# A change to a kernel

A Trainium2 kernel in raw Bass. Each change is traced through the code before it is run; then its result is given, and at the end why.

## The inputs

From the reference program:

~~~python
kernel_name = 'mk_decoder_postln_d1_seqx_r4_4a61b1'
~~~

The reference program's inputs, by name, type and shape:

~~~text
x: float32 [8, 112, 1024]
ctx_4096: float32 [8, 375, 1024]
L0_attn_Wq: float32 [1024, 1024]
L0_attn_Wk: float32 [1024, 1024]
L0_attn_Wv: float32 [1024, 1024]
L0_attn_Wo: float32 [1024, 1024]
L0_ffn_weight: float32 [1024, 1024]
L0_ffn_bias: float32 [1024]
L0_ffn_lora_A: float32 [3, 16, 1024]
L0_ffn_lora_B: float32 [3, 1024, 16]
L0_ffn_lora_start_indices: int32 [4]
~~~

## The kernel

This version passes the check below. Parts that the changes do not touch are left out, as marked.

~~~python
from contextlib import ExitStack
import numpy as np
import concourse.bass as bass
from concourse import mybir
F32 = mybir.dt.float32
F32R = mybir.dt.float32r
I32 = mybir.dt.int32
ALU = mybir.AluOpType
ACT = mybir.ActivationFunctionType
AX = mybir.AxisListType
P = 128
B = 8
S = 112
D = 1024
KT = D // P
HD = 64
PAIRS = D // (2 * HD)
HB = B // 2
HT = HB * S
LK = 375
LKP = LK + 1
CR = 125
CC = LK // CR
R = 16
NA = 3
RA = NA * R
BIAS_ROW = RA
SECOND = 64
EPS = 1e-5
MASKED = -2e9
WARM_UP = 6
SCORE_SCALE = 1.0 / (2.0 * HD ** 0.5)
TILES = B * S // P
ROWS = 3
HALF = D // 2
CJ = 4
CK = KT // CJ
NB = 8
A0, X0, W0, S0, F0 = 0, 57344, 114688, 155648, 192000
BASE = 16512
GROUPS = ([(0, 0), (1, 0), (2, 0), (0, 1), (1, 1), (2, 1), (3, 0), (4, 0), (5, 0), (3, 1), (6, 0),
           (4, 1), (5, 1), (6, 1)]
          + [(0, 0), (1, 0), (2, 0), (0, 1), (1, 1), (2, 1)]
          + [(i, n) for i in range(3, TILES) for n in range(2)])
WO = 2 * TILES
TURNS = ["a0", "a1", "a2", "b0", "a3", "b1", "a4", "b2", "a5", "b3", "a6", "b4", "b5", "b6", "b7"]
AT_TURN = {name: q for q, name in enumerate(TURNS)}
def any_yet(n):
    return n > 0
def group_of(i, n, ffn):
    return next(g for g in range(WO * ffn, WO * ffn + WO) if GROUPS[g] == (i, n))
def pieces(b):
    t, out = b * S, []
    while t < b * S + S:
        i, r = divmod(t, P)
        n = min(P - r, b * S + S - t)
        out.append((i, r, t - b * S, n))
        t += n
    return out
def piece_in(b, which):
    return 16 * sum(len(pieces(c)) > which for c in range(b % ROWS, b + 1, ROWS))
def copies_of(i):
    return [(b, n) for b in range(B) for n, piece in enumerate(pieces(b)) if piece[0] == i]
def tokens_of(b):
    return slice(b * S, b * S + S)
def tile_of(i):
    return slice(i * P, i * P + P)
def segments(i):
    t, out = i * P, []
    while t < i * P + P:
        b, s = divmod(t, S)
        n = min(S - s, i * P + P - t)
        out.append((b, s, t - i * P, n))
        t += n
    return out
def build(nc, x_feat, x_tok, qkv_w, wo_w, ffn_w, ctx_feat, ctx_tok, starts, rotary, causal,
          identity, route, out):
    st = ExitStack()
    with st:
        def at(name, shape, where, dt=F32):
            return nc.alloc_sbuf_tensor_at(name, shape, dt, offset=BASE + where)
        def sem(name):
            return st.enter_context(nc.semaphore(name))
        x1_rows = nc.dram_tensor("x1_rows", [B * S, D], F32, kind="Internal").ap()
# ... lines 85 to 100 left out
        prob_t = [at(f"prob_t{i}", [S, HB, S], S0 + 29184 + 1792 * i) for i in range(4)]
        half_w = [[at(f"wo{n}", [P, NB, 2, HALF], where, F32R) for n, where in enumerate((W0, X0))],
                  [at(f"ffn{n}", [P, NB, 2, HALF], where, F32R) for n, where in enumerate((W0, X0))]]
        wo_raw = [at(f"wo_raw{q}", [P, HALF], F0 + 2048 * q) for q in range(NB)]
        half_raw = [at(f"half_raw{n}", [P, NB, 2, HALF], where) for n, where in enumerate((W0, X0))]
# ... lines 106 to 122 left out
        def small(name, shape, dt=F32):
            size = 4
            for n in shape[1:]:
                size *= n
            spot[0] += -size % 32 + size
            return at(name, shape, spot[0] - (-size % 32 + size), dt)
# ... lines 129 to 146 left out
        bank = [st.enter_context(nc.psum_tensor(f"bank{i}", [P, 512], F32)) for i in range(8)]
        PROD = bank[0:2]
        TURN = bank[2:4]
        SCORE = bank[4:6]
        HEADS = bank[6]
        GROUP = [bank[0], bank[7], bank[1]] + [bank[g % 2] for g in range(2 * WO - 3)]
        MIX = [bank[5], bank[7]]
        CSCORE = bank[4]
        CTURN = bank[6]
# ... lines 156 to 169 left out
        heads_done, heads_rounded = sem("heads_done"), sem("heads_rounded")
        heads_rest = sem("heads_rest")
        routed, power_set = sem("routed"), sem("power_set")
        wo_in = [sem(f"wo_in{q}") for q in range(2 * NB)]
# ... lines 174 to 199 left out
        block = st.enter_context(nc.Block())
        last_s, last_p = PAIRS - 1, PAIRS - 2
        def weight(of, n, k, part):
            q, kk = 4 * (k // 4), k % 4
            return half_w[of][n][:, q:q + 4, part, kk * P:kk * P + P]
        @block.sync
        def _(sp):
# ... lines 207 to 216 left out
            sp.dma_start(w_raw[2][:, :, :], qkv_w[1, 2]).then_inc(w_in[2], 16)
            for s in range(2, PAIRS):
                for w in range(2):
                    sp.wait_ge(w_mixed, 2 * (s - 2) + w + 1)
# ... lines 221 to 223 left out
            def load_wo(n, q):
                kh, j = divmod(q, 4)
                to = wo_raw[q][:, :] if n == 0 else half_raw[1][:, q, 1, :]
                sp.dma_start(to.rearrange("p (k c) -> p k c", k=4),
                             wo_w[4 * n + j, :, 4 * kh:4 * kh + 4, :]).then_inc(wo_in[NB * n + q], 16)
            def load_x(i):
                if i >= 4:
                    sp.wait_ge(turned, 2 * AT_TURN[f"a{i - 4}"] + 2)
                    for b, n in copies_of(i - 4):
                        sp.wait_ge(row_in[n][b % ROWS], piece_in(b, n))
                for b, s, r, n in segments(i):
                    sp.dma_start(x_t[i % 4][r:r + n, :],
                                 x_tok[s:s + n, b, :, :].rearrange("s k f -> s (k f)")
                                 ).then_inc(x_t_in[i % 4], 16)
            def load_cf(m):
                b, j = divmod(m, CJ)
                if b:
                    sp.wait_ge(cscored, CJ * (b - 1) + j + 1)
                sp.dma_start(cf_raw[:, CK * j:CK * j + CK, :],
                             ctx_feat[b, j // 2, :, CK * (j % 2):CK * (j % 2) + CK, :]
                             ).then_inc(cf_in[j], 16)
            def load_ct(b):
                for c in range(CC):
                    if b:
                        sp.wait_ge(ct_used, CC * (b - 1) + c + 1)
                    sp.dma_start(ct[c][0:S, :], ctx_tok[b, 0:S, c, :]).then_inc(ct_in[c], 16)
                    sp.dma_start(ct[c][S:CR, :], ctx_tok[b, S:CR, c, :]).then_inc(ct_in[c], 16)
            def copy_row(b, which):
                if b >= ROWS:
                    sp.wait_ge(turned, 2 * AT_TURN[f"b{b - ROWS}"] + 2)
                i, r, s, n = pieces(b)[which]
                sp.wait_ge(x1_ready, i + 1)
                sp.dma_start(row[b % ROWS][s:s + n, :], x_t[i % 4][r:r + n, :]
                             ).then_inc(row_in[which][b % ROWS], 16)
            def load_ff(u):
                n, q = divmod(u, NB)
                kh, j = divmod(q, 4)
                sp.wait_ge(group_done, group_of(TILES - 1, n, 0) + 1)
                sp.dma_start(half_raw[n][:, q, 1, :].rearrange("p (k c) -> p k c", k=4),
                             ffn_w[1 + 4 * n + j, :, 4 * kh:4 * kh + 4, :]).then_inc(ff_in[u], 16)
            for q in range(NB):
                load_wo(0, q)
            sp.wait_ge(proj_done, 6 * PAIRS)
            for q in range(NB):
                load_wo(1, q)
            for m in range(4):
                load_cf(m)
            for i in range(4):
                sp.wait_ge(wo_rest, 2 * i + 2)
                load_x(i)
            sp.wait_ge(heads_done, 2 * PAIRS)
            load_ct(0)
            sp.dma_start(a_raw[:, :, :], ffn_w[0, :, 0:KT, :]).then_inc(a_in, 16)
            sp.dma_start(b_raw[:, :, :], ffn_w[1:KT + 1, :, KT, :].rearrange("j p c -> p j c")
                         ).then_inc(b_in, 16)
            def store_y(i):
                sp.wait_ge(y_ready, i + 1)
                sp.dma_start(out_rows[tile_of(i), :], y_t[i % 4][:, :]).then_inc(y_out[i % 4], 16)
# ... lines 282 to 341 left out
        def _(pe):
            def project_part(k, w, h, to):
                for a, b in ((w_hi[w], x_hi), (w_hi[w], x_lo), (w_lo[w], x_hi)):
                    last = pe.matmul(to[:, 0:HT], a[:, k, :], b[:, k, HT * h:HT * h + HT],
                                     start=(k == 0 and b is x_hi and a is w_hi[w]),
                                     stop=(k == KT - 1 and a is w_lo[w]))
                return last
            def project(w, h, to):
                for k in range(KT):
                    last = project_part(k, w, h, to)
                last.then_inc(proj_done, 1)
            def turn_v(s, h):
                pe.wait_ge(v_kept, 2 * s + h + 1)
                for b in range(HB):
                    last = pe.transpose(TURN[h][0:S, b * P:(b + 1) * P],
                                        v_feat[:, HB * h + b, :], ident[:, :])
                last.then_inc(v_turned, 1)
            def score(p, u, r):
                for b in range(HB):
                    for h in range(2):
                        rows = slice(HD * h, HD * h + HD)
                        last = pe.matmul(SCORE[h][0:S, b * S:(b + 1) * S],
                                         qk[u][0][rows, HB * r + b, :],
                                         qk[u][1][rows, HB * r + b, :], start=True, stop=True)
                        if b == HB - 1:
                            last.then_inc(scored, 1)
            def turn_prob(p, r):
                for h in range(2):
                    a = 2 * r + h
                    pe.wait_ge(normed, 4 * p + a + 1)
                    if r == 0 and (h == 0 or p == PAIRS - 1):
                        pe.wait_ge(v_tok_kept, 2 * p + 1)
                    elif r == 0:
# ... lines 375 to 383 left out
            def mix_heads(p, r):
                pe.wait_ge(prob_t_kept, 4 * p + 2 * r + 2)
                pe.wait_ge(v_tok_kept, 2 * p + r + 1)
                if any_yet(2 * p + r):
                    pe.wait_ge(heads_rest, 2 * p + r)
                for b in range(HB):
                    for h in range(2):
# ... lines 391 to 443 left out
            turn_v(0, 0)
            for s in range(1, PAIRS - 1):
                step(s, s % 2)
            s, p = last_s, last_p
# ... lines 448 to 468 left out
            mix_heads(p, 0)
            turn_prob(p, 1)
            pe.wait_ge(v_kept, 2 * s + 1)
            project(1, 1, PROD[0])
            mix_heads(p, 1)
            pe.wait_ge(prob_t_kept, 4 * p + 3)
            turn_v(s, 0)
            pe.wait_ge(qk_kept, 4 * s + 3)
            for k in range(KT):
                if k == 2:
                    turn_prob(s, 0)
                last = project_part(k, 2, 1, PROD[1])
            last.then_inc(proj_done, 1)
            pe.wait_ge(qk_kept, 4 * s + 4)
            pe.wait_ge(masked, 4 * s + 2)
            score(s, 1, 1)
            mix_heads(s, 0)
            pe.wait_ge(prob_t_kept, 4 * s + 2)
            turn_v(s, 1)
            def part(of, i, n, k, to, ends=True):
                cols = tile_of(i)
                for a, w in ((act_hi, 0), (act_hi, 1), (act_lo, 0)):
                    last = pe.matmul(to[:, :], a[:, k, cols], weight(of, n, k, w),
                                     start=(k == 0 and a is act_hi and w == 0),
                                     stop=(ends and k == KT - 1 and a is act_lo))
                return last
            def wait_bank(g):
                before = 0 if g == 3 else g - 2
                if before < WO:
                    pe.wait_ge(wo_added, before + 1)
                else:
                    pe.wait_ge(y_kept, before - WO + 1)
            def wo(i, n):
                g = group_of(i, n, 0)
                wait_bank(g)
                pe.wait_ge(wo_rest, NB * (n + 1))
                for k in range(KT):
                    last = part(0, i, n, k, GROUP[g])
                last.then_inc(group_done, 1)
            def ffn(i, n):
                g = group_of(i, n, 1)
                wait_bank(g)
                pe.wait_ge(ff_rest, NB + NB * n)
                pe.wait_ge(turn_rest, 2 * AT_TURN[f"b{i + 1}"] + 2)
                for k in range(KT):
                    part(1, i, n, k, GROUP[g], ends=False)
                pe.wait_ge(b_rest, 1)
                pe.wait_ge(t_rest, 2 * i + 2)
                pe.matmul(GROUP[g][:, :], t_both[:, tile_of(i)], b_hi[:, 4 * n:4 * n + 4, :],
                          start=False, stop=False)
                pe.matmul(GROUP[g][:, :], t_both[:, tile_of(i)], b_lo[:, 4 * n:4 * n + 4, :],
                          start=False, stop=True).then_inc(group_done, 1)
            def turn_tile(i):
                q = AT_TURN[f"a{i}"]
                pe.wait_ge(x1_ready, i + 1)
                if q:
                    pe.wait_ge(turn_rest, 2 * q)
                for c in range(2):
                    for k in range(4):
                        f = (4 * c + k) * P
                        last = pe.transpose(TURN[c][:, k * P:k * P + P], x_t[i % 4][:, f:f + P],
                                            ident[:, :])
                    last.then_inc(turned, 1)
            def turn_row(b):
                q = AT_TURN[f"b{b}"]
                pe.wait_ge(x2_ready, b + 1)
                pe.wait_ge(turn_rest, 2 * q)
                for c in range(2):
                    for k in range(4):
                        f = (4 * c + k) * P
                        last = pe.transpose(TURN[c][:, k * S:k * S + S], row[b % ROWS][:, f:f + P],
                                            ident[0:S, 0:S])
                    last.then_inc(turned, 1)
            def cross_score(b):
                pe.wait_ge(turn_rest, 2 * AT_TURN[f"a{min(b, TILES - 1)}"] + 2)
                if b:
                    pe.wait_ge(cexped, b)
                for j in range(CJ):
                    pe.wait_ge(cf_rest, CJ * b + j + 1)
                    for k in range(CK * j, CK * j + CK):
                        for a, c in ((act_hi, cf_hi), (act_hi, cf_lo), (act_lo, cf_hi)):
                            last = pe.matmul(CSCORE[0:S, 0:LKP], a[:, k, tokens_of(b)], c[:, k, :],
                                             start=(k == 0 and a is act_hi and c is cf_hi),
                                             stop=(k == KT - 1 and a is act_lo))
                    last.then_inc(cscored, 1)
            def turn_cprob(b, low):
                pe.wait_ge(cexped, b + 1)
                if b:
                    pe.wait_ge(cprob_t_kept, b)
                if low:
                    pe.wait_ge(t_added, low)
                for c in range(CC):
                    last = pe.transpose(CTURN[0:CR, c * S:(c + 1) * S],
                                        cprob[:, c * CR:(c + 1) * CR], ident[0:S, 0:S])
                last.then_inc(cturned, 1)
            def cross_mix(b):
                pe.wait_ge(cprob_t_kept, b + 1)
                if b:
                    pe.wait_ge(cadded, 2 * b)
                else:
                    pe.wait_ge(wo_added, 2)
                for c in range(CC):
                    pe.wait_ge(ct_in[c], 32 * (b + 1))
                    for n in range(2):
                        last = pe.matmul(MIX[n][0:S, :], cprob_t[:, c, :],
                                         ct[c][:, HALF * n:HALF * n + HALF],
                                         start=(c == 0), stop=(c == CC - 1))
                    last.then_inc(ct_used, 1)
            def low_rank(i, turns):
                cols = tile_of(i)
                pe.wait_ge(a_rest, 1)
                pe.wait_ge(turn_rest, 2 * AT_TURN[f"b{i + 1}"] + 2)
                pe.wait_ge(cprob_t_kept, turns)
                if i:
                    pe.wait_ge(t_added, i)
                for k in range(KT):
                    if k == 0:
                        pe.matmul(CTURN[:, 0:P], a_both[:, k, :], act_hi[:, k, cols],
                                  start=True, stop=False)
                    pe.matmul(CTURN[0:SECOND, 0:P], a_both[:, k, 0:SECOND],
                              act_lo[:, k, cols], start=False, stop=False)
                    if k > 0:
                        last = pe.matmul(CTURN[:, 0:P], a_both[:, k, :], act_hi[:, k, cols],
                                         start=False, stop=(k == KT - 1))
                last.then_inc(t_done, 1)
            for k in range(KT):
                if k == 0:
                    pe.wait_ge(qk_kept, 4 * PAIRS)
                    pe.wait_ge(heads_rest, 2 * PAIRS - 2)
                if k in (0, 4):
                    pe.wait_ge(wo_rest, 4 + k)
                if k == 3:
                    turn_prob(s, 1)
                if k == 6:
                    mix_heads(s, 1)
                if k == 7:
                    pe.wait_ge(heads_rest, 2 * PAIRS - 1)
                for g in range(3):
                    if k == 0 and g == 2:
                        pe.wait_ge(v_kept, 2 * PAIRS)
                    last = part(0, g, 0, k, GROUP[g])
                    if k == KT - 1:
                        last.then_inc(group_done, 1)
            wo(0, 1)
            wo(1, 1)
            pe.wait_ge(heads_rest, 2 * PAIRS)
            wo(2, 1)
            turn_tile(0)
            wo(3, 0)
            turn_tile(1)
            cross_score(0)
            wo(4, 0)
            turn_cprob(0, 0)
            turn_tile(2)
            wo(5, 0)
            cross_mix(0)
            cross_score(1)
            wo(3, 1)
            turn_cprob(1, 0)
            turn_row(0)
            wo(6, 0)
            cross_mix(1)
            turn_tile(3)
            cross_score(2)
            wo(4, 1)
            turn_cprob(2, 0)
            turn_row(1)
            wo(5, 1)
            cross_mix(2)
            turn_tile(4)
            cross_score(3)
            wo(6, 1)
            turn_cprob(3, 0)
            turn_row(2)
            low_rank(0, 4)
            ffn(0, 0)
            cross_mix(3)
            turn_tile(5)
            cross_score(4)
            low_rank(1, 4)
            ffn(1, 0)
            turn_cprob(4, 2)
            turn_row(3)
            turn_tile(6)
            low_rank(2, 5)
            ffn(2, 0)
            cross_mix(4)
            cross_score(5)
            ffn(0, 1)
            turn_cprob(5, 3)
            turn_row(4)
            ffn(1, 1)
            cross_mix(5)
            cross_score(6)
            ffn(2, 1)
            turn_cprob(6, 3)
            turn_row(5)
            low_rank(3, 7)
            ffn(3, 0)
            cross_mix(6)
            cross_score(7)
            ffn(3, 1)
            turn_cprob(7, 4)
            turn_row(6)
            low_rank(4, 8)
            ffn(4, 0)
            cross_mix(7)
            ffn(4, 1)
            low_rank(5, 8)
            ffn(5, 0)
            turn_row(7)
            ffn(5, 1)
            low_rank(6, 8)
            ffn(6, 0)
            ffn(6, 1)
        @block.scalar
        def _(act):
            act.dma_start(turn[:, :], rotary).then_inc(const_in, 16)
            act.dma_start(ident[:, :], identity).then_inc(const_in, 16)
            act.dma_start(mask[:, :], causal).then_inc(const_in, 16)
            act.dma_start(route_c[:, :], route).then_inc(const_in, 16)
            act.dma_start(starts_i[:, :], starts).then_inc(const_in, 16)
            def round_w(s, w):
                if w < 2:
                    act.wait_ge(w_mixed, 2 * (s - 1) + w + 1)
                else:
                    act.wait_ge(w_in[2], 16 * s + 16)
                act.wait_ge(proj_done, 6 * (s - 1) + 2 * w + 2)
                src = w_mix if w < 2 else w_raw[2]
                act.activation(w_hi[w][:, :, :], src[:, :, :], ACT.Copy).then_inc(w_rounded, 1)
            def keep_v(s, h, done, frm):
                act.wait_ge(proj_done, done)
                if any_yet(2 * (s - 1) + h + 1):
                    act.wait_ge(v_turned, 2 * (s - 1) + h + 1)
                act.activation(v_feat[:, HB * h:HB * h + HB, :], frm[:, 0:HT],
                               ACT.Copy).then_inc(v_kept, 1)
            def keep_v_tok(s, h):
                act.wait_ge(v_turned, 2 * s + h + 1)
                act.activation(v_tok[:, HB * h:HB * h + HB, :], TURN[h][0:S, :],
                               ACT.Copy).then_inc(v_tok_kept, 1)
            def exponentials(p, r):
                for h in range(2):
                    a = 2 * r + h
                    act.wait_ge(shifted, 4 * p + a + 1)
                    for b in range(HB):
                        last = act.activation(prob[a][:, b, :], prob[a][:, b, :], ACT.Exp,
                                              bias=shift[:, a, b:b + 1], scale=SCORE_SCALE,
                                              accum_out=total[:, a, b:b + 1])
                    last.then_inc(exped, 1)
            def keep_prob_t(p, r):
                for h in range(2):
                    a = 2 * r + h
                    act.wait_ge(prob_turned, 4 * p + a + 1)
                    if any_yet(2 * (p - 1) + r + 1):
                        act.wait_ge(heads_done, 2 * (p - 1) + r + 1)
                    act.activation(prob_t[a][:, :, :], TURN[h][0:S, 0:HT],
                                   ACT.Copy).then_inc(prob_t_kept, 1)
            def round_heads(p, r):
                act.wait_ge(heads_done, 2 * p + r + 1)
                act.activation(act_hi[:, p, HT * r:HT * r + HT], HEADS[:, 0:HT],
                               ACT.Copy).then_inc(heads_rounded, 1)
# ... lines 730 to 744 left out
            def round_x(k):
                act.wait_ge(x_in[k], 16)
                act.activation(x_hi[:, k, :], x_raw[:, k, :], ACT.Copy).then_inc(x_rounded, 1)
# ... lines 748 to 761 left out
            keep_v_tok(0, 0)
            for s in range(1, PAIRS - 1):
                step(s)
            def round_wo(q):
                n, at_q = divmod(q, NB)
                act.wait_ge(wo_in[q], 16)
                act.wait_ge(proj_done, 6 * PAIRS - 2 + (0, 0, 0, 1, 1, 1, 2, 2)[at_q] if n == 0
                            else 6 * PAIRS)
                src = wo_raw[q][:, :] if n == 0 else half_raw[1][:, at_q, 1, :]
                act.activation(half_w[0][n][:, at_q, 0, :], src, ACT.Copy).then_inc(wo_rounded, 1)
# ... lines 772 to 798 left out
            for q in range(NB + 4, 2 * NB):
                round_wo(q)
            def round_cf(m):
                b, j = divmod(m, CJ)
                act.wait_ge(cf_in[j], 16 * b + 16)
                act.activation(cf_hi[:, CK * j:CK * j + CK, :], cf_raw[:, CK * j:CK * j + CK, :],
                               ACT.Copy).then_inc(cf_rounded, 1)
            def norm_x1(i):
                act.wait_ge(shift_set[0], i + 1)
                act.activation(x_t[i % 4][:, :], x_t[i % 4][:, :], ACT.Identity,
                               bias=norm[0][:, i, 5:6], scale=norm[0][:, i, 4:5]).then_inc(x1_ready, 1)
            def norm_x2(b):
                act.wait_ge(shift_set[1], b + 1)
                act.activation(row[b % ROWS][:, :], row[b % ROWS][:, :], ACT.Identity,
                               bias=norm[1][:, b, 5:6], scale=norm[1][:, b, 4:5]).then_inc(x2_ready, 1)
            def round_turned(name):
                q, i = AT_TURN[name], int(name[1:])
                cols, w = (tile_of(i), P) if name[0] == "a" else (tokens_of(i), S)
                for c in range(2):
                    act.wait_ge(turned, 2 * q + c + 1)
                    act.activation(act_hi[:, 4 * c:4 * c + 4, cols],
                                   TURN[c][:, 0:4 * w].rearrange("p (k s) -> p k s", k=4),
                                   ACT.Copy).then_inc(turn_rounded, 1)
            def cross_exp(b):
                act.wait_ge(cshifted, b + 1)
                if b:
                    act.wait_ge(cturned, b)
                act.activation(cprob[:, 0:LK], CSCORE[0:S, 0:LK], ACT.Exp,
                               bias=ctop[:, b, 1:2], accum_out=ctop[:, b, 2:3]).then_inc(cexped, 1)
            def keep_cprob_t(b):
                act.wait_ge(cturned, b + 1)
                if b:
                    act.wait_ge(ct_used, CC * b)
                act.activation(cprob_t[:, :, :], CTURN[0:CR, 0:CC * S],
                               ACT.Copy).then_inc(cprob_t_kept, 1)
            def round_ff(u):
                n, q = divmod(u, NB)
                if q // 4 == n:
                    act.wait_ge(ff_added, 4 * n + q % 4 + 1)
                else:
                    act.wait_ge(ff_in[u], 16)
                act.activation(half_w[1][n][:, q, 0, :], half_raw[n][:, q, 1, :],
                               ACT.Copy).then_inc(ff_rounded, 1)
            def round_low():
                act.wait_ge(a_in, 16)
                act.activation(a_both[:, :, 0:SECOND], a_raw[:, :, 0:SECOND],
                               ACT.Copy).then_inc(a_rounded, 1)
                act.wait_ge(b_in, 16)
                act.activation(b_hi[:, :, :], b_raw[:, :, :], ACT.Copy).then_inc(b_rounded, 1)
            def keep_t_part(i):
                act.wait_ge(t_done, i + 1)
                if i:
                    act.wait_ge(t_rest, 2 * i)
                act.activation(t_sum[:, :], CTURN[SECOND:SECOND + RA, 0:P],
                               ACT.Copy).then_inc(t_part_kept, 1)
            def keep_y(i, n):
                f = group_of(i, n, 1)
                act.wait_ge(group_done, f + 1)
                if n == 0 and i >= 4:
                    act.wait_ge(y_out[i % 4], 16)
                elif n == 0:
                    act.wait_ge(turned, 2 * AT_TURN[f"a{i + 3}"] + 2)
                    for b, which in copies_of(i + 3):
                        act.wait_ge(row_in[which][b % ROWS], piece_in(b, which))
                act.activation(y_t[i % 4][:, HALF * n:HALF * n + HALF], GROUP[f][:, :],
                               ACT.Copy).then_inc(y_kept, 1)
            def norm_y(i):
                act.wait_ge(shift_set[2], i + 1)
                act.activation(y_t[i % 4][:, :], y_t[i % 4][:, :], ACT.Identity,
                               bias=norm[2][:, i, 5:6], scale=norm[2][:, i, 4:5]).then_inc(y_ready, 1)
            for m in range(4):
                round_cf(m)
            norm_x1(0)
            round_turned("a0")
            norm_x1(1)
            round_low()
            round_turned("a1")
            norm_x1(2)
            cross_exp(0)
            for m in range(4, 8):
                round_cf(m)
            keep_cprob_t(0)
            round_turned("a2")
            norm_x2(0)
            cross_exp(1)
            for m in range(8, 12):
                round_cf(m)
            norm_x1(3)
            keep_cprob_t(1)
            round_turned("b0")
            round_turned("a3")
            norm_x2(1)
            cross_exp(2)
            for m in range(12, 16):
                round_cf(m)
            norm_x1(4)
            keep_cprob_t(2)
            round_turned("b1")
            for u in range(4):
                round_ff(u)
            norm_x1(5)
            round_turned("a4")
            norm_x2(2)
            cross_exp(3)
            for u in range(4, 8):
                round_ff(u)
            for m in range(16, 20):
                round_cf(m)
            keep_cprob_t(3)
            round_turned("b2")
            norm_x1(6)
            keep_t_part(0)
            keep_y(0, 0)
            round_turned("a5")
            norm_x2(3)
            keep_t_part(1)
            cross_exp(4)
            for m in range(20, 24):
                round_cf(m)
            keep_y(1, 0)
            keep_cprob_t(4)
            round_turned("b3")
            round_turned("a6")
            keep_t_part(2)
            for u in range(8, 12):
                round_ff(u)
            keep_y(2, 0)
            norm_x2(4)
            cross_exp(5)
            for u in range(12, 16):
                round_ff(u)
            for m in range(24, 28):
                round_cf(m)
            keep_y(0, 1)
            keep_cprob_t(5)
            round_turned("b4")
            norm_y(0)
            keep_y(1, 1)
            norm_x2(5)
            cross_exp(6)
            for m in range(28, 32):
                round_cf(m)
            norm_y(1)
            keep_y(2, 1)
            keep_cprob_t(6)
            round_turned("b5")
            keep_t_part(3)
            norm_y(2)
            keep_y(3, 0)
            norm_x2(6)
            cross_exp(7)
            keep_y(3, 1)
            keep_cprob_t(7)
            round_turned("b6")
            keep_t_part(4)
            norm_y(3)
            keep_y(4, 0)
            norm_x2(7)
            keep_y(4, 1)
            keep_t_part(5)
            norm_y(4)
            keep_y(5, 0)
            round_turned("b7")
            keep_y(5, 1)
            keep_t_part(6)
            norm_y(5)
            keep_y(6, 0)
            i = TILES - 1
            act.wait_ge(shift_set[2], i + 1)
            act.activation(y_t[i % 4][:, 0:HALF], y_t[i % 4][:, 0:HALF], ACT.Identity,
                           bias=norm[2][:, i, 5:6], scale=norm[2][:, i, 4:5]).then_inc(last_ready[0], 1)
        @block.vector
        def _(dve):
# ... lines 972 to 1003 left out
            def keep_qk(u, w, h, done, frm):
                dve.wait_ge(proj_done, done)
                dve.tensor_tensor(qk[u][w][:, HB * h:HB * h + HB, :],
                                  frm[:, 0:HT].rearrange("p (b s) -> p b s", b=HB),
                                  scale, ALU.mult).then_inc(qk_kept, 1)
# ... lines 1009 to 1038 left out
            def rest_heads(p, r):
                dve.wait_ge(heads_rounded, 2 * p + r + 1)
                dve.tensor_tensor(act_lo[:, p, HT * r:HT * r + HT], HEADS[:, 0:HT],
                                  act_hi[:, p, HT * r:HT * r + HT].bitcast(F32),
                                  ALU.subtract).then_inc(heads_rest, 1)
            def step(s, u):
                p = s - 1
# ... lines 1046 to 1057 left out
            for w in range(2):
                for h in range(2):
                    keep_qk(0, w, h, 2 * w + h + 1, (PROD, SCORE)[w][h])
            for s in range(1, PAIRS - 1):
                step(s, s % 2)
            s, p = last_s, last_p
# ... lines 1064 to 1080 left out
            def centre(which, i, width):
                v = norm[which][0:width, i, :]
                dve.wait_ge(aggr[which], i + 1)
                dve.tensor_scalar(v[:, 2:3], v[:, 1:2], EPS, None, ALU.add).then_inc(var_set[which], 1)
                dve.tensor_scalar(v[:, 3:4], v[:, 0:1], -1.0, None, ALU.mult).then_inc(var_set[which], 1)
            def add_wo(g):
                i, n = GROUPS[g]
                cols, slot = slice(HALF * n, HALF * n + HALF), i % 4
                if n == 0:
                    dve.wait_ge(x_t_in[slot], 32 if i < 4 else 64)
                dve.wait_ge(group_done, g + 1)
                dve.tensor_tensor(x_t[slot][:, cols], GROUP[g][:, :], x_t[slot][:, cols],
                                  ALU.add).then_inc(wo_added, 1)
                dve.wait_ge(wo_added, g + 1)
                dve.bn_stats(stats[:, slot, n, :], x_t[slot][:, cols]).then_inc(wo_stats, 1)
                if n == 1:
                    dve.wait_ge(wo_stats, g + 1)
                    dve.bn_aggr(norm[0][:, i, 0:2], stats[:, slot, :, :]).then_inc(aggr[0], 1)
                    centre(0, i, P)
            def rest_turned(name):
                q, i = AT_TURN[name], int(name[1:])
                cols, w = (tile_of(i), P) if name[0] == "a" else (tokens_of(i), S)
                for c in range(2):
                    ks = slice(4 * c, 4 * c + 4)
                    dve.wait_ge(turn_rounded, 2 * q + c + 1)
                    dve.tensor_tensor(act_lo[:, ks, cols],
                                      TURN[c][:, 0:4 * w].rearrange("p (k s) -> p k s", k=4),
                                      act_hi[:, ks, cols].bitcast(F32),
                                      ALU.subtract).then_inc(turn_rest, 1)
            def cross_top(b):
                dve.wait_ge(cscored, CJ * b + CJ)
                dve.tensor_reduce(ctop[:, b, 0:1], CSCORE[0:S, 0:LK], AX.X,
                                  ALU.max).then_inc(ctopped, 1)
                dve.wait_ge(ctopped, b + 1)
                dve.tensor_scalar(ctop[:, b, 1:2], ctop[:, b, 0:1], -1.0, None,
                                  ALU.mult).then_inc(cshifted, 1)
            def add_row(b):
                dve.wait_ge(cexped, b + 1)
                dve.reciprocal(ctop[:, b, 3:4], ctop[:, b, 2:3]).then_inc(cinverted, 1)
                for n in range(len(pieces(b))):
                    dve.wait_ge(row_in[n][b % ROWS], piece_in(b, n))
                dve.wait_ge(ct_used, CC * b + CC)
                dve.wait_ge(cinverted, b + 1)
                for n in range(2):
                    cols = slice(HALF * n, HALF * n + HALF)
                    dve.scalar_tensor_tensor(out=row[b % ROWS][:, cols], in0=MIX[n][0:S, :],
                                             scalar=ctop[:, b, 3:4], in1=row[b % ROWS][:, cols],
                                             op0=ALU.mult, op1=ALU.add).then_inc(cadded, 1)
                for n in range(2):
                    cols = slice(HALF * n, HALF * n + HALF)
                    dve.wait_ge(cadded, 2 * b + n + 1)
                    dve.bn_stats(stats[0:S, 4, n, :], row[b % ROWS][:, cols]).then_inc(cstats, 1)
                dve.wait_ge(cstats, 2 * b + 2)
                dve.bn_aggr(norm[1][:, b, 0:2], stats[0:S, 4, :, :]).then_inc(aggr[1], 1)
                centre(1, b, S)
            def mask_t(i):
                dve.wait_ge(t_part_kept, i + 1)
                dve.tensor_tensor(t_sum[:, :], CTURN[0:RA, 0:P], t_sum[:, :],
                                  ALU.add).then_inc(t_added, 1)
                dve.wait_ge(low_set, 2)
                dve.wait_ge(t_added, i + 1)
                for b, _, r, n in segments(i):
                    cols = slice(i * P + r, i * P + r + n)
                    dve.tensor_scalar(t_both[0:RA, cols], t_sum[:, r:r + n], sel[:, b:b + 1], None,
                                      ALU.mult).then_inc(t_rounded, 1)
                for m, (b, _, r, n) in enumerate(segments(i)):
                    cols = slice(i * P + r, i * P + r + n)
                    dve.wait_ge(t_rounded, 2 * i + m + 1)
                    dve.scalar_tensor_tensor(out=t_both[SECOND:SECOND + RA, cols],
                                             in0=t_sum[:, r:r + n], scalar=sel[:, b:b + 1],
                                             in1=t_both[0:RA, cols].bitcast(F32),
                                             op0=ALU.mult, op1=ALU.subtract).then_inc(t_rest, 1)
            def measure_y(i, n):
                f = group_of(i, n, 1)
                if i == TILES - 1 and n == 1:
                    dve.wait_ge(group_done, f + 1)
                    src = GROUP[f][:, :]
                else:
                    dve.wait_ge(y_kept, f - WO + 1)
                    src = y_t[i % 4][:, HALF * n:HALF * n + HALF]
                dve.bn_stats(stats[:, i % 4, n, :], src).then_inc(y_stats, 1)
                if n == 1:
                    dve.wait_ge(y_stats, f - WO + 1)
                    dve.bn_aggr(norm[2][:, i, 0:2], stats[:, i % 4, :, :]).then_inc(aggr[2], 1)
                    centre(2, i, P)
            for g in range(3):
                add_wo(g)
            dve.wait_ge(heads_done, 2 * PAIRS)
            dve.memset(t_both[32:SECOND, :].bitcast(F32), 1.0).then_inc(low_set, 1)
            dve.memset(t_both[SECOND:P, :].bitcast(F32), 0.0).then_inc(low_set, 1)
            for g in range(3, 6):
                add_wo(g)
            rest_turned("a0")
            rest_turned("a1")
            add_wo(6)
            cross_top(0)
            add_wo(7)
            rest_turned("a2")
            add_wo(8)
            add_row(0)
            cross_top(1)
            add_wo(9)
            rest_turned("b0")
            add_row(1)
            add_wo(10)
            rest_turned("a3")
            cross_top(2)
            add_wo(11)
            rest_turned("b1")
            add_wo(12)
            add_row(2)
            rest_turned("a4")
            cross_top(3)
            add_wo(13)
            rest_turned("b2")
            mask_t(0)
            measure_y(0, 0)
            add_row(3)
            rest_turned("a5")
            mask_t(1)
            cross_top(4)
            measure_y(1, 0)
            rest_turned("b3")
            rest_turned("a6")
            mask_t(2)
            measure_y(2, 0)
            add_row(4)
            cross_top(5)
            measure_y(0, 1)
            rest_turned("b4")
            measure_y(1, 1)
            add_row(5)
            cross_top(6)
            measure_y(2, 1)
            rest_turned("b5")
            mask_t(3)
            measure_y(3, 0)
            add_row(6)
            cross_top(7)
            measure_y(3, 1)
            rest_turned("b6")
            mask_t(4)
            measure_y(4, 0)
            add_row(7)
            measure_y(4, 1)
            mask_t(5)
            measure_y(5, 0)
            rest_turned("b7")
            measure_y(5, 1)
            mask_t(6)
            measure_y(6, 0)
            measure_y(6, 1)
            i = TILES - 1
            dve.wait_ge(rstd_set[2], i + 1)
            dve.tensor_scalar(y_t[i % 4][:, HALF:D], GROUP[2 * WO - 1][:, :], norm[2][:, i, 0:1],
                              norm[2][:, i, 4:5], ALU.subtract, ALU.mult).then_inc(last_ready[1], 1)
        @block.gpsimd
        def _(pool):
            pool.memset(minus_half[:, :], -0.5).then_inc(power_set, 1)
            def mix_w(w):
                raw = w_raw[w][:, :, :].rearrange("p k (h t i) -> p (k h) t i", h=2, t=2)
                mix = w_mix[:, :, :].rearrange("p k (h t i) -> p (k h) t i", h=2, t=2)
                pool.tensor_tensor(mix[:, :, 0, :], raw[:, :, 0, :], raw[:, :, 1, :], ALU.add)
                return pool.tensor_tensor(mix[:, :, 1, :], raw[:, :, 0, :], raw[:, :, 1, :],
                                          ALU.subtract)
            def rest_w(w):
                src = w_mix if w < 2 else w_raw[2]
                return pool.tensor_tensor(w_lo[w][:, :, :], src[:, :, :],
                                          w_hi[w][:, :, :].bitcast(F32), ALU.subtract)
# ... lines 1250 to 1264 left out
            pool.wait_ge(w0_rest[1], 1)
            for s in range(1, PAIRS):
                prepare_w(s)
            def rest_wo(q):
                n, at_q = divmod(q, NB)
                pool.wait_ge(wo_rounded, q + 1)
                src = wo_raw[q][:, :] if n == 0 else half_raw[1][:, at_q, 1, :]
                pool.tensor_tensor(half_w[0][n][:, at_q, 1, :], src,
                                   half_w[0][n][:, at_q, 0, :].bitcast(F32),
                                   ALU.subtract).then_inc(wo_rest, 1)
            def rest_cf(m):
                j = m % CJ
                pool.wait_ge(cf_rounded, m + 1)
                pool.tensor_tensor(cf_lo[:, CK * j:CK * j + CK, :], cf_raw[:, CK * j:CK * j + CK, :],
                                   cf_hi[:, CK * j:CK * j + CK, :].bitcast(F32),
                                   ALU.subtract).then_inc(cf_rest, 1)
            def power(which, i, width):
                v = norm[which][0:width, i, :]
                pool.wait_ge(var_set[which], 2 * i + 2)
                pool.tensor_tensor(v[:, 4:5], v[:, 2:3], minus_half[0:width, :],
                                   ALU.pow).then_inc(rstd_set[which], 1)
                pool.wait_ge(rstd_set[which], i + 1)
                pool.tensor_tensor(v[:, 5:6], v[:, 3:4], v[:, 4:5],
                                   ALU.mult).then_inc(shift_set[which], 1)
            def add_one(u):
                n, q = divmod(u, NB)
                block = half_raw[n][:, q, 1, P * (q % 4):P * (q % 4) + P]
                pool.wait_ge(ff_in[u], 16)
                pool.tensor_tensor(block, block, ident[:, :], ALU.add).then_inc(ff_added, 1)
            def rest_ff(u):
                n, q = divmod(u, NB)
                pool.wait_ge(ff_rounded, u + 1)
                pool.tensor_tensor(half_w[1][n][:, q, 1, :], half_raw[n][:, q, 1, :],
                                   half_w[1][n][:, q, 0, :].bitcast(F32),
                                   ALU.subtract).then_inc(ff_rest, 1)
            def rest_low():
                pool.wait_ge(a_rounded, 1)
                pool.tensor_tensor(a_both[:, :, SECOND:P], a_raw[:, :, SECOND:P],
                                   a_both[:, :, 0:SECOND].bitcast(F32),
                                   ALU.subtract).then_inc(a_rest, 1)
                pool.wait_ge(b_rounded, 1)
                pool.tensor_tensor(b_lo[:, :, :], b_raw[:, :, :], b_hi[:, :, :].bitcast(F32),
                                   ALU.subtract).then_inc(b_rest, 1)
            pool.wait_ge(power_set, 1)
            for q in range(2 * NB):
                rest_wo(q)
            rest_cf(0)
            rest_cf(1)
            power(0, 0, P)
            rest_cf(2)
            rest_cf(3)
            power(0, 1, P)
            rest_low()
            power(0, 2, P)
            for m in range(4, 8):
                rest_cf(m)
            power(1, 0, S)
            for m in range(8, 12):
                rest_cf(m)
            power(0, 3, P)
            power(1, 1, S)
            rest_cf(12)
            rest_cf(13)
            power(0, 4, P)
            rest_cf(14)
            rest_cf(15)
            for u in range(4):
                add_one(u)
            rest_ff(0)
            rest_ff(1)
            power(0, 5, P)
            rest_ff(2)
            rest_ff(3)
            power(1, 2, S)
            rest_ff(4)
            rest_ff(5)
            rest_cf(16)
            rest_cf(17)
            power(0, 6, P)
            rest_ff(6)
            rest_ff(7)
            rest_cf(18)
            rest_cf(19)
            power(1, 3, S)
            for m in range(20, 24):
                rest_cf(m)
            for u in range(8, 12):
                rest_ff(u)
            power(1, 4, S)
            for u in range(12, 16):
                add_one(u)
            rest_ff(12)
            rest_ff(13)
            rest_cf(24)
            rest_cf(25)
            rest_ff(14)
            rest_ff(15)
            rest_cf(26)
            rest_cf(27)
            power(2, 0, P)
            power(1, 5, S)
            rest_cf(28)
            rest_cf(29)
            power(2, 1, P)
            rest_cf(30)
            rest_cf(31)
            power(2, 2, P)
            power(1, 6, S)
            power(2, 3, P)
            power(1, 7, S)
            for i in range(4, TILES):
                power(2, i, P)
def constants():
    freq = (1.0 / 10000.0 ** (np.arange(0, HD, 2, dtype=np.float32) / np.float32(HD))).astype(np.float32)
    angle = np.arange(S, dtype=np.float32)[None, :] * freq[:, None]
    sin, cos = np.sin(angle), np.cos(angle)
    rotary = np.concatenate([cos + sin, cos - sin] * 2, 0).astype(np.float32)
    causal = np.where(np.tril(np.ones((S, S), bool)), 0.0, MASKED).astype(np.float32)
    route = np.empty((RA, B + 1), np.float32)
    route[:, :B] = np.arange(B)
    route[:, B] = np.arange(RA) // R + 2
    return {"rotary": rotary, "causal": causal, "identity": np.eye(P, dtype=np.float32), "route": route}
def tiles(w):
    return w.reshape(KT, P, KT, P).transpose(2, 1, 0, 3)
def kernel(**inputs):
    import concourse.bacc as bacc
    from concourse.bass_utils import run_bass_kernel_spmd as run
    a = {k: np.asarray(v) for k, v in inputs.items()}
    x, ctx = a["x"], a["ctx_4096"]
    order = np.arange(D).reshape(D // HD, HD // 2, 2).transpose(0, 2, 1).reshape(-1)
    qkv = np.stack([tiles(a["L0_attn_Wq"][:, order]), tiles(a["L0_attn_Wk"][:, order]),
                    tiles(a["L0_attn_Wv"])], 1)
    ffn = np.zeros((KT + 1, P, KT + 1, P), np.float32)
    ffn[0, :, :KT, :RA] = a["L0_ffn_lora_A"].reshape(RA, KT, P).transpose(2, 1, 0)
    ffn[0, :, :KT, SECOND:SECOND + RA] = ffn[0, :, :KT, :RA]
    ffn[1:, :, :KT, :] = tiles(a["L0_ffn_weight"].T)
    ffn[1:, :RA, KT, :] = a["L0_ffn_lora_B"].transpose(0, 2, 1).reshape(RA, KT, P).transpose(1, 0, 2)
    ffn[1:, SECOND:SECOND + RA, KT, :] = ffn[1:, :RA, KT, :]
    ffn[1:, BIAS_ROW, KT, :] = a["L0_ffn_bias"].reshape(KT, P)
    ctx_feat = np.zeros((B, 2, P, KT // 2, LKP), np.float32)
    ctx_feat[..., :LK] = ctx.transpose(0, 2, 1).reshape(B, 2, KT // 2, P, LK).transpose(0, 1, 3, 2, 4)
    starts = a["L0_ffn_lora_start_indices"]
    arrays = {
# ... lines 1408 to 1410 left out
        "wo_w": tiles(a["L0_attn_Wo"]),
        "ffn_w": ffn,
        "ctx_feat": ctx_feat,
        "ctx_tok": ctx.reshape(B, CC, CR, D).transpose(0, 2, 1, 3),
# ... lines 1415 to 1419 left out
    args = {k: nc.dram_tensor(k, v.shape, mybir.dt.from_np(v.dtype), kind="ExternalInput").ap()
            for k, v in arrays.items()}
    out = nc.dram_tensor("out", (B, S, D), F32, kind="ExternalOutput").ap()
# ... lines 1423 to 1426 left out
~~~

## The check

Each version is built for the chip and then run in the instruction-level simulator with its race detector on. The run must end, and the outputs must be finite and agree with the reference within bounds. A version can fail by a data race, a semaphore race, a deadlock, NaN or inf, wrong values, a read of memory that it has not written, or a refusal by the build. The simulator fills memory that was never written with NaN and refuses most reads of bytes that still belong to an earlier tile.

## Change 1, to the kernel above

~~~diff
--- before.py
+++ after.py
@@ -38,7 +38,7 @@
 NB = 8
 A0, X0, W0, S0, F0 = 0, 57344, 114688, 155648, 192000
 BASE = 16512
-GROUPS = ([(0, 0), (1, 0), (2, 0), (0, 1), (1, 1), (2, 1), (3, 0), (4, 0), (5, 0), (3, 1), (6, 0),
+GROUPS = ([(0, 0), (1, 0), (2, 0), (3, 0), (0, 1), (1, 1), (2, 1), (4, 0), (5, 0), (3, 1), (6, 0),
            (4, 1), (5, 1), (6, 1)]
           + [(0, 0), (1, 0), (2, 0), (0, 1), (1, 1), (2, 1)]
           + [(i, n) for i in range(3, TILES) for n in range(2)])
@@ -505,13 +505,15 @@
                 for k in range(KT):
                     last = part(0, i, n, k, GROUP[g])
                 last.then_inc(group_done, 1)
-            def ffn(i, n):
+            def ffn(i, n, turns=0):
                 g = group_of(i, n, 1)
                 wait_bank(g)
                 pe.wait_ge(ff_rest, NB + NB * n)
                 pe.wait_ge(turn_rest, 2 * AT_TURN[f"b{i + 1}"] + 2)
                 for k in range(KT):
                     part(1, i, n, k, GROUP[g], ends=False)
+                    if n == 0 and k == 2:
+                        low_rank(i, turns)
                 pe.wait_ge(b_rest, 1)
                 pe.wait_ge(t_rest, 2 * i + 2)
                 pe.matmul(GROUP[g][:, :], t_both[:, tile_of(i)], b_hi[:, 4 * n:4 * n + 4, :],
@@ -609,12 +611,12 @@
                     last = part(0, g, 0, k, GROUP[g])
                     if k == KT - 1:
                         last.then_inc(group_done, 1)
+            pe.wait_ge(heads_rest, 2 * PAIRS)
+            wo(3, 0)
             wo(0, 1)
             wo(1, 1)
-            pe.wait_ge(heads_rest, 2 * PAIRS)
+            turn_tile(0)
             wo(2, 1)
-            turn_tile(0)
-            wo(3, 0)
             turn_tile(1)
             cross_score(0)
             wo(4, 0)
@@ -640,18 +642,15 @@
             wo(6, 1)
             turn_cprob(3, 0)
             turn_row(2)
-            low_rank(0, 4)
-            ffn(0, 0)
+            ffn(0, 0, 4)
             cross_mix(3)
             turn_tile(5)
             cross_score(4)
-            low_rank(1, 4)
-            ffn(1, 0)
+            ffn(1, 0, 4)
             turn_cprob(4, 2)
             turn_row(3)
+            ffn(2, 0, 5)
             turn_tile(6)
-            low_rank(2, 5)
-            ffn(2, 0)
             cross_mix(4)
             cross_score(5)
             ffn(0, 1)
@@ -663,23 +662,19 @@
             ffn(2, 1)
             turn_cprob(6, 3)
             turn_row(5)
-            low_rank(3, 7)
-            ffn(3, 0)
+            ffn(3, 0, 7)
             cross_mix(6)
             cross_score(7)
             ffn(3, 1)
             turn_cprob(7, 4)
             turn_row(6)
-            low_rank(4, 8)
-            ffn(4, 0)
+            ffn(4, 0, 8)
             cross_mix(7)
             ffn(4, 1)
-            low_rank(5, 8)
-            ffn(5, 0)
+            ffn(5, 0, 8)
             turn_row(7)
             ffn(5, 1)
-            low_rank(6, 8)
-            ffn(6, 0)
+            ffn(6, 0, 8)
             ffn(6, 1)
         @block.scalar
         def _(act):
@@ -875,58 +870,66 @@
             round_turned("a1")
             norm_x1(2)
             cross_exp(0)
-            for m in range(4, 8):
-                round_cf(m)
+            round_cf(4)
+            round_cf(5)
             keep_cprob_t(0)
             round_turned("a2")
+            round_cf(6)
+            round_cf(7)
             norm_x2(0)
             cross_exp(1)
-            for m in range(8, 12):
-                round_cf(m)
+            round_cf(8)
+            round_cf(9)
             norm_x1(3)
             keep_cprob_t(1)
             round_turned("b0")
+            round_cf(10)
+            round_cf(11)
             round_turned("a3")
             norm_x2(1)
             cross_exp(2)
-            for m in range(12, 16):
-                round_cf(m)
+            round_cf(12)
+            round_cf(13)
             norm_x1(4)
             keep_cprob_t(2)
             round_turned("b1")
+            round_cf(14)
+            round_cf(15)
             for u in range(4):
                 round_ff(u)
             norm_x1(5)
+            for u in range(4, 8):
+                round_ff(u)
             round_turned("a4")
             norm_x2(2)
             cross_exp(3)
-            for u in range(4, 8):
-                round_ff(u)
-            for m in range(16, 20):
-                round_cf(m)
+            round_cf(16)
+            round_cf(17)
             keep_cprob_t(3)
             round_turned("b2")
             norm_x1(6)
             keep_t_part(0)
+            round_cf(18)
+            round_cf(19)
             keep_y(0, 0)
             round_turned("a5")
             norm_x2(3)
             keep_t_part(1)
             cross_exp(4)
-            for m in range(20, 24):
-                round_cf(m)
+            round_cf(20)
+            round_cf(21)
             keep_y(1, 0)
             keep_cprob_t(4)
             round_turned("b3")
-            round_turned("a6")
+            round_cf(22)
+            round_cf(23)
             keep_t_part(2)
-            for u in range(8, 12):
+            for u in range(8, 16):
                 round_ff(u)
             keep_y(2, 0)
+            round_turned("a6")
             norm_x2(4)
             cross_exp(5)
-            for u in range(12, 16):
-                round_ff(u)
             for m in range(24, 28):
                 round_cf(m)
             keep_y(0, 1)
@@ -1171,8 +1174,8 @@
             for g in range(3, 6):
                 add_wo(g)
             rest_turned("a0")
+            add_wo(6)
             rest_turned("a1")
-            add_wo(6)
             cross_top(0)
             add_wo(7)
             rest_turned("a2")
@@ -1201,9 +1204,9 @@
             cross_top(4)
             measure_y(1, 0)
             rest_turned("b3")
-            rest_turned("a6")
             mask_t(2)
             measure_y(2, 0)
+            rest_turned("a6")
             add_row(4)
             cross_top(5)
             measure_y(0, 1)
@@ -1350,17 +1353,13 @@
                 rest_cf(m)
             for u in range(8, 12):
                 rest_ff(u)
-            power(1, 4, S)
             for u in range(12, 16):
                 add_one(u)
-            rest_ff(12)
-            rest_ff(13)
-            rest_cf(24)
-            rest_cf(25)
-            rest_ff(14)
-            rest_ff(15)
-            rest_cf(26)
-            rest_cf(27)
+            for u in range(12, 16):
+                rest_ff(u)
+            power(1, 4, S)
+            for m in range(24, 28):
+                rest_cf(m)
             power(2, 0, P)
             power(1, 5, S)
             rest_cf(28)
~~~

### Trace

**Step 1. The diff, hunk by hunk.**
- `GROUPS`: (3,0) moves from group 6 to group 3, and (0,1), (1,1), (2,1) become 4, 5, 6. This touches `group_done`, `wo_added`, `wo_stats` and the banks in `GROUP`.
- `ffn`: gains `turns` and calls `low_rank` after k == 2 when n == 0. This touches bank 6 (`CTURN`), `t_done`, `t_added` and `cprob_t_kept`.
- PE head: the wait `heads_rest` 16 and `wo(3, 0)` come first, and `turn_tile(0)` goes before `wo(2, 1)`.
- PE tail: the separate `low_rank` calls go, and `turn_tile(6)` follows `ffn(2, 0, 5)`.
- Scalar: the `round_cf` calls are split into pairs around other work, while `round_ff` and `round_turned("a6")` move. This touches `cf_rounded`, `ff_rounded`, `turn_rounded`.
- Vector: `add_wo(6)` goes before `rest_turned("a1")`, and `rest_turned("a6")` goes after `measure_y(2, 0)`.
- Pool: only the stretch around `power(1, 4, S)` changes, with `rest_ff(12..15)` and `rest_cf(24..27)` regrouped.

**Step 2. Group numbers against issue order.** The k loop issues groups 0, 1, 2. Then come (3,0)=3, (0,1)=4, (1,1)=5, (2,1)=6, (4,0)=7, (5,0)=8, (3,1)=9, (6,0)=10, then 11, 12, 13. `group_done` therefore counts in the order that `add_wo(g)` expects. `n == 1` groups still come as tiles 0 to 6, so `dve.wait_ge(aggr[which], i + 1)` stays matched.

**Step 3. Banks for the moved groups.** `GROUP[3]` is bank 0, `GROUP[4]` bank 1, `GROUP[5]` bank 0, `GROUP[6]` bank 1. Group 3 waits `wo_added` 1 (group 0, bank 0). Group 4 has before = 2 and waits 3 (group 2, bank 1). Group 6 waits 5 (group 4, bank 1). Each bank is read before `start` overwrites it, by `before = 0 if g == 3 else g - 2`.

**Step 4. Does `wo(3, 0)` read heads that are not rounded?** Tile 3 covers columns 384 to 511 and HT is 448, so it needs the second half of pair 7. `pe.wait_ge(heads_rest, 2 * PAIRS)` now stands before it. `mix_heads(s, 1)` has already been issued at k == 6, and the DVE side cannot depend on `add_wo`, which is defined after the left-out stretch. The new place of the wait is sound.

**Step 5. Is `x_t[3]` loaded for `add_wo(3)`?** Tile 3 splits into 64 tokens of batch 3 and 64 of batch 4, two copies, so 32 is the full count. `dve.wait_ge(x_t_in[slot], 32 if i < 4 else 64)` covers it. `stats` slot 3, n = 0, is kept until group 9, since slots 0, 1 and 2 serve the groups in between.

**Step 6. `turn_tile(0)` before `wo(2, 1)`.** It waits `x1_ready` 1, from `norm_x1(0)`, from `power(0, 0, P)`, from `add_wo(4)`. Group 4 is already issued. `round_turned("a0")` writes columns 0 to 127 while `wo(2, 1)` reads 256 to 383, so the bytes are disjoint. DVE next does `rest_turned("a0")`, then `add_wo(6)`, which waits `group_done` 7, and PE reaches that without needing a1. Nothing circular here.

**Step 7. First split of `round_cf`: m = 4 to 7.** Scalar now runs `round_cf(4)`, `round_cf(5)`, `keep_cprob_t(0)`, `round_turned("a2")`, `round_cf(6)`, `round_cf(7)`, `norm_x2(0)`. Pool runs `power(0, 2, P)`, rest_cf 4 to 7, `power(1, 0, S)`. Do the waits before `round_cf(6)` need something Pool does after `rest_cf(6)`? `keep_cprob_t(0)` needs `cturned` 1: PE has `wo(4, 0)` (before = 5, `wo_added` 6), then `turn_cprob(0, 0)`. `round_turned("a2")` needs `turn_tile(2)`, thus `x1_ready` 3, from `power(0, 2, P)`, which Pool has already passed. `norm_x2(0)` comes after `round_cf(7)`, so this pair passes.

**Step 8. Middle split: m = 8 to 11.** The new scalar order is:
- `cross_exp(1)`
- `round_cf(8)`, `round_cf(9)`
- `norm_x1(3)`
- `keep_cprob_t(1)`, `round_turned("b0")`
- `round_cf(10)`, `round_cf(11)`

`norm_x1(3)` begins with `act.wait_ge(shift_set[0], i + 1)`, that is, 4. Who raises `shift_set[0]` to 4? The only increment is the second instruction of `power(0, i, P)`. Calls for i = 0, 1, 2 give 3, so the fourth must come from `power(0, 3, P)`.

Where does Pool call it? This part is printed in full and untouched: `for m in range(8, 12): rest_cf(m)`, then `power(0, 3, P)`, then `power(1, 1, S)`. So `rest_cf(10)` and `rest_cf(11)` come first.

`rest_cf(10)` waits `pool.wait_ge(cf_rounded, m + 1)`, 11. `cf_rounded` gets one increment per `round_cf`. After `round_cf(9)` it holds 10. The eleventh comes only from `round_cf(10)`, which sits behind `norm_x1(3)` on the scalar queue.

**Step 9. Can anything break the circle?** Scalar stands at `shift_set[0]` >= 4 with the value 3. Pool stands at `cf_rounded` >= 11 with the value 10. Each queue is in order; the Trainium skill gives ScalarE and GpSimdE strict FIFO queues, so no later `round_cf(10)` slips ahead. Before the change `for m in range(8, 12): round_cf(m)` stood in front of `norm_x1(3)`, which supplied 12. No other code increments either semaphore: the pool hunk starts much later, at `power(1, 4, S)`, and the printed helpers show one source each. The wait is permanent whatever the timing. PE also stops, at `cross_score(2)` on `cf_rest` or earlier on `x1_ready` 4.

**Step 10. Remaining places, briefly.** The next split, m = 12 to 15, has `round_cf(12)`, `round_cf(13)`, `norm_x1(4)`; Pool has `rest_cf(12)`, `rest_cf(13)`, `power(0, 4, P)`, which agrees. For m = 16 to 19, Pool does 16 and 17 before `power(0, 6, P)` and 18, 19 before `power(1, 3, S)`, while scalar has 18 and 19 ahead of `norm_x2(3)`, which agrees too. `low_rank` inside `ffn` writes bank 6 while banks 0 or 1 stay open; by the Trainium skill's page "PSUM — Partial Sum Buffer" a start clears only its own bank, so the open sum survives. The turn order with "a6" after "b3" still follows `TURNS`. These lie past the stop.

**Step 11. Weighing.** The left-out lines of `kernel`, `step`, `prepare_w` and the SP loads do not bear on the two queues, whose ends are printed. No earlier race or illegal operand appeared among the changed accesses up to that point. The forecast is a hang between `norm_x1(3)` on the scalar engine and `rest_cf(10)` on Pool, certain on every schedule.

Verdict before the run: it deadlocks (chance of passing: 2 in 100).

### Result

The version deadlocked.

~~~text
DeadlockException: Deadlock detected!
simulate(): machine quiescent with 21 timeline(s) still parked — deadlock:
  core 0 I-2732: parked on SemWait { wait: SyncWait { sync_type: semaphore, id: 208, ant_name: Some("cprob_t_kept"), wait_mode: sem_ge_imm, wait_value: Some(2), wait_reg: None }, receive_overhead_ns: 12 }
  core 0 I-298: parked on SemWait { wait: SyncWait { sync_type: semaphore, id: 201, ant_name: Some("ct_used"), wait_mode: sem_ge_imm, wait_value: Some(4), wait_reg: None }, receive_overhead_ns: 0 }
  core 0 I-4336: parked on SemWait { wait: SyncWait { sync_type: semaphore, id: 179, ant_name: Some("shift_set0"), wait_mode: sem_ge_imm, wait_value: Some(4), wait_reg: None }, receive_overhead_ns: 8 }
  core 0 I-5192: parked on SemWait { wait: SyncWait { sync_type: semaphore, id: 190, ant_name: Some("turn_rounded"), wait_mode: sem_ge_imm, wait_value: Some(7), wait_reg: None }, receive_overhead_ns: 7 }
  core 0 I-5728: parked on SemWait { wait: SyncWait { sync_type: semaphore, id: 196, ant_name: Some("cf_rounded"), wait_mode: sem_ge_imm, wait_value: Some(11), wait_reg: None }, receive_overhead_ns: 35 }
[cut]
~~~

## Trying a fix

Steps 8 and 9 found this fault. The printed I-4336 is `norm_x1(3)` at `shift_set0` 4, and I-5728 is `rest_cf(10)` at `cf_rounded` 11; the list is cut. `power(0, 3, P)` has to precede `rest_cf(10)` on Pool, which keeps the scalar split that the change wants.

~~~diff
--- before.py
+++ after.py
@@ -1323,7 +1323,9 @@
                 rest_cf(m)
             power(1, 0, S)
-            for m in range(8, 12):
-                rest_cf(m)
+            rest_cf(8)
+            rest_cf(9)
             power(0, 3, P)
+            rest_cf(10)
+            rest_cf(11)
             power(1, 1, S)
             rest_cf(12)
~~~

`power(0, 3, P)` now needs only `add_wo(9)`, whose group `wo(3, 1)` comes after `cross_score(1)` and needs `cf_rest` 8, already supplied. Scalar then reaches `round_cf(10)` and `round_cf(11)`, and `power(1, 1, S)` still precedes what `norm_x2(1)` needs. All counts stay the same. The later splits agree when walked. The risk left is the unprinted load order on SP, chiefly for `round_ff(4)` to `round_ff(7)`, which now precede `round_turned("a4")`. Chance of passing: 87 in 100.

The patched version passed the check.

The pass confirms the circle that the forecast placed in these two queues; the patched version was not run on a chip. The patch cures the fault and keeps the scalar split whole. It gives up the freedom of `rest_cf(10)` and `rest_cf(11)` to run ahead of `power(0, 3, P)`. Putting `round_cf(10)` and `round_cf(11)` back before `norm_x1(3)` would also break the circle, at the cost of that split. The SP load order was a guess at left-out lines.

## Why change 1 failed

The deciding rule is in the code: a wait holds everything behind it on its engine, and each of the two semaphores has one source. The Trainium skill gives both engines strict FIFO queues, so a chip would hang too (not run there). Before the change, `for m in range(8, 12): round_cf(m)` stood ahead of `norm_x1(3)`, so Pool could finish its four `rest_cf` calls first.

The trace in hindsight. The forecast was right, and by the real cause. Steps 8 and 9 decided it; the message prints the awaited values, and the counts reached follow from the code.

Step 9 has a false side remark: "PE also stops, at `cross_score(2)` on `cf_rest` or earlier on `x1_ready` 4". PE issues `cross_mix(1)` before `turn_tile(3)` and `cross_score(2)`, and stops there on `cprob_t_kept` 2, since `keep_cprob_t(1)` lies behind `norm_x1(3)`.

Step 4 left the last DVE `rest_heads` calls to left-out lines. The failing run settles that doubt: it got well beyond `wo(3, 0)`. The pairs for m = 12 to 19 that step 10 closed stand unchanged in the patched version, and its pass agrees with that step.

To carry over. When a batch of increments on one queue is split around a call that waits on another engine, check that the other engine reaches the increment for that call before it waits for the part of the batch now placed later.
